# A change to a kernel

A Trainium2 kernel in Tile for eight cores. Each change is traced through the code before it is run; then its result is given, and at the end why.

## The inputs

From the reference program:

~~~python
kernel_name = 'mk_audio_tower_d1_tok_audfeat768_r4_4eade9'
~~~

The reference program's inputs, by name, type and shape, before any split over the cores:

~~~text
x: bfloat16 [128, 125, 192]
L0_tok_gamma: bfloat16 [192]
L0_tok_beta: bfloat16 [192]
L0_tok_w: bfloat16 [192]
L0_tok_b: bfloat16 [1]
L0_attn_w_qkv: bfloat16 [192, 2304]
L0_attn_w_out: bfloat16 [768, 192]
L0_attn_b_out: bfloat16 [192]
L0_ffn_shared_gate: bfloat16 [192, 384]
L0_ffn_shared_up: bfloat16 [192, 384]
L0_ffn_shared_down: bfloat16 [384, 192]
L0_ffn_routed_gate: bfloat16 [3, 192, 384]
L0_ffn_routed_up: bfloat16 [3, 192, 384]
L0_ffn_routed_down: bfloat16 [3, 384, 192]
L0_ffn_router_w: bfloat16 [192, 3]
L0_ffn_routing_bias: bfloat16 [3]
~~~

## The kernel

This version passes the check below.

~~~python
import numpy as np
import ml_dtypes
from contextlib import ExitStack
import concourse.bass as bass
import concourse.tile as tile
from concourse import mybir
BF = mybir.dt.bfloat16
F32 = mybir.dt.float32
I32 = mybir.dt.int32
ACT = mybir.ActivationFunctionType
ALU = mybir.AluOpType
AX = mybir.AxisListType
ET = mybir.EngineType
NB, NT, KP, D = 16, 125, 87, 192
H, DH, E, I = 12, 64, 3, 384
HP = H // 2
INNER = H * DH
GB = 4
NG = NB // GB
GT = GB * KP
CH = 116
NCH = GT // CH
EPS = 1e-5
BIG = 1e26
TAB = "exp_and_others"
TAB0 = "natural_log_exp_and_others"
def input_shard_spec():
    return {"x": (("core_a", "core_b", "hbm"), None, None)}
def kernel(tc, ins, outs):
    nc = tc.nc
    out = outs[0]
    x = ins["x"]
    ident_np = np.eye(128, dtype=np.float32).astype(ml_dtypes.bfloat16)
    iota_np = np.broadcast_to(np.arange(KP, dtype=np.float32), (128, KP)).astype(ml_dtypes.bfloat16)
    cb_np = np.concatenate([ident_np, iota_np], axis=1)
    tri_np = np.where(np.arange(NT)[None, :] < np.arange(128)[:, None], -1e-30, 0.0).astype(np.float32)
    cb_d = nc.inline_tensor(np.ascontiguousarray(cb_np), name="cbf")
    tri_d = nc.inline_tensor(tri_np, name="ctri")
    with ExitStack() as es:
        cp = es.enter_context(tc.sbuf_pool(name="const", bufs=1))
        wk = es.enter_context(tc.sbuf_pool(name="work", bufs=2))
        pp = es.enter_context(tc.psum_pool(name="ps", bufs=8))
        es.enter_context(tc.manual_schedule(engines={ET.PE, ET.Activation, ET.DVE, ET.Pool}))
        TT = nc.vector.tensor_tensor
        STT = nc.vector.scalar_tensor_tensor
        TS = nc.vector.tensor_scalar
        MM = nc.tensor.matmul
        def ps(dtype=F32):
            return pp.tile([128, 512 if dtype == F32 else 1024], dtype, name="bank", tag="bank")
        dma = nc.sync.dma_start
        cb = cp.tile([128, 128 + KP], BF, name="cb")
        tri = cp.tile([128, NT], F32, name="tri")
        x_sb = cp.tile([128, NB, D], BF, name="x_sb")
        gb = cp.tile([128, 3, D], BF, name="gb")
        b0 = cp.tile([128, 1], BF, name="b0")
        xv = x[:, :, :].rearrange("b n d -> n b d")
        def load_x(g):
            dma(out=x_sb[:NT, g * GB:(g + 1) * GB, :], in_=xv[:, g * GB:(g + 1) * GB, :])
        load_x(0)
        dma(out=gb[:, 0, :], in_=ins["L0_tok_gamma"][:].partition_broadcast(128))
        dma(out=gb[:, 1, :], in_=ins["L0_tok_w"][:].partition_broadcast(128))
        dma(out=cb[:, :], in_=cb_d[:, :])
        dma(out=tri[:, :], in_=tri_d[:, :])
        dma(out=gb[:, 2, :], in_=ins["L0_tok_beta"][:].partition_broadcast(128))
        dma(out=b0[:, :], in_=ins["L0_tok_b"][:].partition_broadcast(128))
        wqkv = cp.tile([128, 2, 3 * INNER], BF, name="wqkv")
        dma(out=wqkv[:, 0, :], in_=ins["L0_attn_w_qkv"][0:128, :])
        dma(out=wqkv[64:128, 1, :], in_=ins["L0_attn_w_qkv"][128:192, :])
        load_x(1)
        load_x(2)
        load_x(3)
        ident = cb[:, 0:128]
        iota = cb[:, 128:128 + KP]
        dma(out=x_sb[NT:NT + 1, :, :], in_=ins["L0_attn_b_out"][:].partition_broadcast(NB).unsqueeze(0))
        wo = cp.tile([128, HP, D], BF, name="wo")
        dma(out=wo[:, :, :], in_=ins["L0_attn_w_out"][:, :].rearrange("(a p) d -> p a d", p=128))
        rw = cp.tile([128, 3, E], BF, name="rw")
        rwd = ins["L0_ffn_router_w"]
        dma(out=rw[:, 0, :], in_=rwd[0:128, :])
        dma(out=rw[0:64, 1, :], in_=rwd[128:192, :])
        dma(out=rw[64:128, 1, :], in_=rwd[0:64, :])
        dma(out=rw[:, 2, :], in_=rwd[64:192, :])
        rb = cp.tile([128, E], BF, name="rb")
        dma(out=rb[:, :], in_=ins["L0_ffn_routing_bias"][:].partition_broadcast(128))
        wgu = cp.tile([128, 2, 2, 4, I], BF, name="wgu")
        for j, nm in enumerate(("gate", "up")):
            s = ins["L0_ffn_shared_" + nm]
            r = ins["L0_ffn_routed_" + nm]
            dma(out=wgu[:, 0, j, 0, :], in_=s[0:128, :])
            dma(out=wgu[0:64, 1, j, 0, :], in_=s[128:192, :])
            dma(out=wgu[:, 0, j, 1:4, :], in_=r[:, 0:128, :].rearrange("e k i -> k e i"))
            dma(out=wgu[0:64, 1, j, 1:4, :], in_=r[:, 128:192, :].rearrange("e k i -> k e i"))
        wd = cp.tile([128, 4, 3, D], BF, name="wd")
        dma(out=wd[:, 0, :, :], in_=ins["L0_ffn_shared_down"][:, :].rearrange("(a p) d -> p a d", p=128))
        dma(out=wd[:, 1:4, :, :].rearrange("p e a d -> p (e a) d"),
            in_=ins["L0_ffn_routed_down"][:, :, :].rearrange("e (a p) d -> p (e a) d", p=128))
        ones = cp.tile([128, 1], BF, name="ones")
        P = cp.tile([128, NB, 2 * CH + KP], BF, name="P")
        V1 = [cp.tile([128, GB, H, DH + 1], BF, name=f"V{i}") for i in range(2)]
        zz = cp.tile([128, NB, 2, H], F32, name="zz")
        fl = cp.tile([128, 1], F32, name="fl")
        epst = cp.tile([128, 1], F32, name="epst")
        nc.gpsimd.memset(epst[:, :], EPS)
        mhalf = cp.tile([128, GB], F32, name="mhalf")
        nmr = cp.tile([128, GB], F32, name="nmr")
        nc.gpsimd.memset(mhalf[:, :], -0.5)
        nc.gpsimd.memset(P[96:128, 0:GB, CH:CH + KP], 1.0)
        nc.vector.memset(wqkv[0:64, 1, :], 0.0)
        nc.vector.memset(V1[0][:, :, :, DH:], 1.0)
        nc.vector.memset(P[:, :, 0:CH], 0.0)
        nc.gpsimd.memset(P[96:128, GB:2 * GB, CH:CH + KP], 1.0)
        nc.gpsimd.memset(V1[1][:, :, :, DH:], 1.0)
        nc.gpsimd.memset(ones[:, :], 1.0)
        nc.gpsimd.memset(fl[:, :], 0.0)
        nc.gpsimd.memset(P[:, 0:GB, CH + KP:], 0.0)
        nc.gpsimd.memset(P[96:128, 2 * GB:, CH:CH + KP], 1.0)
        def fills():
            nc.gpsimd.memset(P[:, GB:, CH + KP:], 0.0)
            nc.gpsimd.memset(wgu[64:128, 1, :, :, :].bitcast(F32), 0.0)
            nc.gpsimd.tensor_scalar(out=wd[:].rearrange("p e a d -> p (e a d)"),
                                    in0=wd[:].rearrange("p e a d -> p (e a d)"), scalar1=0.5, scalar2=None, op0=ALU.mult)
        nc.scalar.preload_act_table_set(TAB0)
        gw = cp.tile([128, D], F32, name="gw")
        junk = cp.tile([128, 2, D], F32, name="junk")
        gsum = cp.tile([128, 1], F32, name="gsum")
        bsum = cp.tile([128, 1], F32, name="bsum")
        csum = cp.tile([128, 1], F32, name="csum")
        xn = cp.tile([128, NB, D], BF, name="xn")
        rank = cp.tile([128, NB], F32, name="rank")
        sc = cp.tile([128, NB], F32, name="sc")
        rstd = cp.tile([128, NB], F32, name="rstd")
        mv = cp.tile([128, NB, 2], F32, name="mv")
        G = [dict() for _ in range(NG)]
        def rsqrt(o, var, tmp):
            nc.gpsimd.tensor_scalar(out=tmp, in0=var, scalar1=EPS, scalar2=None, op0=ALU.add)
            nc.gpsimd.tensor_tensor(out=o, in0=tmp, in1=mhalf[:o.shape[0], 0:o.shape[1]], op=ALU.pow)
        ticks = [0]
        due = {}
        def defer(d, f):
            due.setdefault(ticks[0] + d, []).append(f)
        def run(fs):
            for f in fs:
                ticks[0] += 1
                for q in due.pop(ticks[0], []):
                    q()
                f()
        def flush():
            while due:
                ticks[0] += 1
                for q in due.pop(ticks[0], []):
                    q()
        def sel_a(g):
            bs = range(g * GB, (g + 1) * GB)
            gs = slice(g * GB, (g + 1) * GB)
            n = NT
            dot = wk.tile([128, GB], F32, name="dot")
            st = wk.tile([128, GB, 6], F32, name="st")
            t = wk.tile([128, 6, GB], F32, name="tsm")
            s3 = wk.tile([128, 3, GB], BF, name="s3")
            G[g]["s3"] = s3
            mean, var = mv[:n, gs, 0], mv[:n, gs, 1]
            for i, b in enumerate(bs):
                nc.vector.bn_stats(out=st[:n, i, :], in_=x_sb[:n, b, :])
                if i > 0:
                    nc.vector.bn_aggr(out=mv[:n, b - 1, :], in_=st[:n, i - 1, :])
            if g == 0:
                STT(out=gw[:], in0=gb[:, 0, :], scalar=1.0, in1=gb[:, 1, :], op0=ALU.mult, op1=ALU.mult, accum_out=gsum[:])
            nc.vector.bn_aggr(out=mv[:n, bs[-1], :], in_=st[:n, GB - 1, :])
            if g == 0:
                nc.scalar.activation(out=t[:n, 5], in_=var, func=ACT.Ln, bias=epst[:n, 0:1])
                nc.scalar.activation(out=t[:n, 0], in_=t[:n, 5], func=ACT.Exp, scale=-0.5)
                nc.scalar.preload_act_table_set(TAB)
            else:
                TS(out=t[:n, 5], in0=var, scalar1=EPS, scalar2=None, op0=ALU.add)
                ib = wk.tile([128, GB], I32, name="ib")
                TS(out=ib[:n], in0=t[:n, 5].bitcast(I32), scalar1=1, scalar2=None, op0=ALU.arith_shift_right)
                TS(out=t[:n, 0].bitcast(I32), in0=ib[:n], scalar1=-1, scalar2=0x5f375a86, op0=ALU.mult, op1=ALU.add)
                for _ in range(2):
                    TT(out=t[:n, 1], in0=t[:n, 0], in1=t[:n, 0], op=ALU.mult)
                    STT(out=t[:n, 2], in0=t[:n, 1], scalar=-0.5, in1=t[:n, 5], op0=ALU.mult, op1=ALU.mult)
                    STT(out=t[:n, 0], in0=t[:n, 2], scalar=1.5, in1=t[:n, 0], op0=ALU.add, op1=ALU.mult)
            for i, b in enumerate(bs):
                STT(out=junk[:n, i % 2], in0=x_sb[:n, b, :], scalar=1.0, in1=gw[:n], op0=ALU.mult, op1=ALU.mult,
                    accum_out=dot[:n, i:i + 1])
                if g == 0 and i == 0:
                    TS(out=gsum[:], in0=gsum[:], scalar1=-1.0, scalar2=None, op0=ALU.mult)
            def rest():
                TT(out=t[:n, 1], in0=t[:n, 0], in1=t[:n, 0], op=ALU.mult)
                STT(out=t[:n, 2], in0=var, scalar=EPS, in1=t[:n, 1], op0=ALU.add, op1=ALU.mult)
                TS(out=t[:n, 2], in0=t[:n, 2], scalar1=-0.5, scalar2=1.5, op0=ALU.mult, op1=ALU.add)
                TT(out=rstd[:n, gs], in0=t[:n, 0], in1=t[:n, 2], op=ALU.mult)
                STT(out=t[:n, 3], in0=mean, scalar=gsum[:n, 0:1], in1=dot[:n, :], op0=ALU.mult, op1=ALU.add)
                if g == 0:
                    STT(out=nmr[:n], in0=mean, scalar=-1.0, in1=rstd[:n, gs], op0=ALU.mult, op1=ALU.mult)
                    STT(out=junk[:, 0], in0=gb[:, 2, :], scalar=1.0, in1=gb[:, 1, :], op0=ALU.mult, op1=ALU.mult,
                        accum_out=bsum[:])
                    TT(out=csum[:], in0=bsum[:], in1=b0[:], op=ALU.add)
                TT(out=t[:n, 4], in0=t[:n, 3], in1=rstd[:n, gs], op=ALU.mult)
                TS(out=sc[:n, gs], in0=t[:n, 4], scalar1=csum[:n, 0:1], scalar2=None, op0=ALU.add)
                nc.vector.tensor_copy(out=s3[:n, 0], in_=sc[:n, gs])
                TT(out=t[:n, 5], in0=sc[:n, gs], in1=s3[:n, 0], op=ALU.subtract)
                nc.vector.tensor_copy(out=s3[:n, 1], in_=t[:n, 5])
                TT(out=s3[:n, 2], in0=t[:n, 5], in1=s3[:n, 1], op=ALU.subtract)
                for i, b in enumerate(bs):
                    if g == 0:
                        nc.scalar.activation(out=xn[:n, b, :], in_=x_sb[:n, b, :], func=ACT.Identity,
                                             scale=rstd[:n, b:b + 1], bias=nmr[:n, i:i + 1])
                    else:
                        nc.gpsimd.tensor_scalar(out=xn[:n, b, :], in0=x_sb[:n, b, :], scalar1=mv[:n, b, 0:1],
                                                scalar2=rstd[:n, b:b + 1], op0=ALU.subtract, op1=ALU.mult)
            rest()
        def sel_b(g):
            bs = range(g * GB, (g + 1) * GB)
            n = NT
            s3 = G[g]["s3"]
            srow = ps()
            for i, b in enumerate(bs):
                for k in range(3):
                    MM(srow[:n, i * n:(i + 1) * n], lhsT=s3[:n, k, i:i + 1].to_broadcast([n, n]),
                       rhs=ident[:n, :n], start=(k == 0), stop=(k == 2))
            jk = wk.tile([128, NT], BF, name="jk")
            for i, b in enumerate(bs):
                STT(out=jk[:n], in0=srow[:n, i * n:(i + 1) * n], scalar=sc[:n, b:b + 1], in1=tri[:n],
                    op0=ALU.subtract, op1=ALU.is_gt, accum_out=rank[:n, b:b + 1])
                TS(out=P[:n, b, CH:CH + KP], in0=iota[:n], scalar1=rank[:n, b:b + 1], scalar2=None, op0=ALU.is_equal)
        def sel_c(g):
            n = NT
            G[g]["xnT"] = xnT = wk.tile([128, 2, GT], BF, name="xnT")
            for k in range(2):
                gx = ps()
                for i in range(GB):
                    b = g * GB + i
                    MM(gx[:, i * KP:(i + 1) * KP], lhsT=xn[:n, b, k * 64:k * 64 + 128], rhs=P[:n, b, CH:CH + KP],
                       start=True, stop=True)
                if k == 0 or g > 0:
                    nc.scalar.copy(out=xnT[:, k, :], in_=gx[:, 0:GT])
                else:
                    nc.vector.tensor_copy(out=xnT[:, k, :], in_=gx[:, 0:GT])
        def alloc_qkv(g):
            G[g]["qT"] = wk.tile([128, HP, GT], BF, name="qT")
            G[g]["kT"] = wk.tile([128, HP, GT], BF, name="kT")
            G[g]["oT"] = wk.tile([128, HP, GT], BF, name="oT")
        def qk_unit(g, p):
            xnT = G[g]["xnT"]
            for j in range(2):
                t = ps()
                e0 = j * INNER + p * 128
                for k in range(2):
                    MM(t[:, 0:GT], lhsT=wqkv[:, k, e0:e0 + 128], rhs=xnT[:, k, :], start=(k == 0), stop=(k == 1))
                if j == 0:
                    nc.scalar.copy(out=G[g]["qT"][:, p, :], in_=t[:, 0:GT])
                else:
                    (nc.scalar.copy if p % 2 else nc.vector.tensor_copy)(out=G[g]["kT"][:, p, :], in_=t[:, 0:GT])
        def v_unit(g, b):
            xnT = G[g]["xnT"]
            bs = slice(b * KP, (b + 1) * KP)
            for j in range(2):
                t = ps()
                e0 = 2 * INNER + j * 384
                for k in range(2):
                    MM(t[:KP, 0:384], lhsT=xnT[:, k, bs], rhs=wqkv[:, k, e0:e0 + 384], start=(k == 0), stop=(k == 1))
                nc.scalar.copy(out=V1[g % 2][:KP, b, j * 6:(j + 1) * 6, 0:DH],
                               in_=t[:KP, 0:384].rearrange("p (h d) -> p h d", h=6))
        def qkv_units(g):
            alloc_qkv(g)
            return [lambda p=p: qk_unit(g, p) for p in range(HP)] + [lambda b=b: v_unit(g, b) for b in range(GB)]
        def at_r(g, u, mx=False):
            qT, kT = G[g]["qT"], G[g]["kT"]
            b, hf = divmod(u, 2)
            bs = slice(b * KP, (b + 1) * KP)
            w = 3 * KP
            def scores(T, a, bb, start):
                for j in range(3):
                    for par in range(2):
                        r = slice(par * 64, par * 64 + 64)
                        MM(T[par][:KP, j * KP:(j + 1) * KP], lhsT=a[r, hf * 3 + j, bs], rhs=bb[r, hf * 3 + j, bs],
                           start=start, stop=True, skip_group_check=not start)
            if mx:
                S = [ps(), ps()]
                scores(S, qT, kT, True)
                nm = wk.tile([128, 2, 3], BF, name="nm", bufs=1)
                for par in range(2):
                    nc.vector.tensor_reduce(out=nm[:KP, par], in_=S[par][:KP, 0:w].rearrange("p (j m) -> p j m", j=3),
                                            axis=AX.X, op=ALU.max, negate=True)
            T = [ps(), ps()]
            if mx:
                for par in range(2):
                    for j in range(3):
                        MM(T[par][:KP, j * KP:(j + 1) * KP], lhsT=nm[:KP, par, j:j + 1].to_broadcast([KP, KP]),
                           rhs=ident[:KP, :KP], start=(j == 0), stop=False, skip_group_check=True)
            scores(T, kT, qT, not mx)
            at = wk.tile([128, 2, w], BF, name="at", bufs=4)
            for par in range(2):
                nc.scalar.activation(out=at[:KP, par, :], in_=T[par][:KP, 0:w], func=ACT.Exp, scale=DH ** -0.5)
            G[g]["at", u] = at
        def at_c(g, u):
            at = G[g]["at", u]
            b, hf = divmod(u, 2)
            O = ps()
            for j in range(3):
                for par in range(2):
                    i = 2 * j + par
                    MM(O[:KP, i * (DH + 1):(i + 1) * (DH + 1)], lhsT=at[:KP, par, j * KP:(j + 1) * KP],
                       rhs=V1[g % 2][:KP, b, hf * 6 + i, :], start=True, stop=True)
            if hf == 0:
                G[g]["o", b] = wk.tile([128, H, DH], BF, name="o", bufs=3)
            Ov = O[:KP, 0:6 * (DH + 1)].rearrange("p (h d) -> p h d", h=6)
            hs = slice(hf * 6, hf * 6 + 6)
            z = zz[:KP, g * GB + b, :, hs]
            nc.vector.tensor_copy(out=z[:, 0], in_=Ov[:, :, DH])
            nc.vector.reciprocal(out=z[:, 1], in_=z[:, 0])
            TT(out=G[g]["o", b][:KP, hs, :], in0=Ov[:, :, 0:DH], in1=z[:, 1].unsqueeze(2).to_broadcast([KP, 6, DH]), op=ALU.mult)
        def at_x(g, b):
            o = G[g]["o", b]
            tp = ps(BF)
            for p in range(HP):
                nc.tensor.transpose(tp[:, p * 88:p * 88 + KP], in_=o[:KP, 2 * p:2 * p + 2, :].rearrange("p h d -> p (h d)"),
                                    identity=ident[:KP, :KP])
            nc.scalar.copy(out=G[g]["oT"][:, :, b * KP:(b + 1) * KP], in_=tp[:, 0:HP * 88].rearrange("p (a n) -> p a n", a=HP)[:, :, 0:KP])
        def alloc_ffn(g):
            G[g]["h"] = wk.tile([128, NCH, D], F32, name="h")
            G[g]["hn"] = wk.tile([128, NCH, 2 * D], BF, name="hn", bufs=1)
            G[g]["hnT"] = wk.tile([128, 3, GT], BF, name="hnT")
            G[g]["lp"] = None
        def wout(g, c):
            n = CH
            hp = ps()
            hs = hp[:n, 0:D]
            t0 = g * GT + c * CH
            bl = list(range(t0 // KP, (t0 + CH - 1) // KP + 1))
            for i, b in enumerate(bl):
                o = CH + t0 - b * KP
                MM(hs, lhsT=P[:NT + 1, b, o:o + CH], rhs=x_sb[:NT + 1, b, :], start=(i == 0), stop=False)
            for p in range(HP):
                MM(hs, lhsT=G[g]["oT"][:, p, c * CH:(c + 1) * CH], rhs=wo[:, p, :], start=False, stop=(p == HP - 1))
            st = wk.tile([128, 6], F32, name="st2")
            nc.vector.bn_stats(out=st[:n, :], in_=hs)
            nc.scalar.copy(out=G[g]["h"][:n, c, :], in_=hs)
            m2 = wk.tile([128, 4], F32, name="m2", bufs=3)
            nc.vector.bn_aggr(out=m2[:n, 0:2], in_=st[:n, :])
            rsqrt(m2[:n, 2:3], m2[:n, 1:2], m2[:n, 3:4])
            G[g]["m2", c] = m2
        def ln_a(g, c):
            n = CH
            h, m2 = G[g]["h"], G[g]["m2", c]
            hf = wk.tile([128, D], F32, name="hf", bufs=3)
            TS(out=hf[:n, :], in0=h[:n, c, :], scalar1=m2[:n, 0:1], scalar2=m2[:n, 2:3], op0=ALU.subtract, op1=ALU.mult)
            G[g]["hf", c] = hf
        def ln_b(g, c):
            n = CH
            hn, hf = G[g]["hn"], G[g]["hf", c]
            nc.scalar.copy(out=hn[:n, c, 0:D], in_=hf[:n])
            nc.gpsimd.tensor_tensor(out=hn[:n, c, D:], in0=hf[:n], in1=hn[:n, c, 0:D], op=ALU.subtract)
        def tr(g, c):
            n = CH
            hn, hnT = G[g]["hn"], G[g]["hnT"]
            tp = ps(BF)
            for k in range(3):
                nc.tensor.transpose(tp[:, k * CH:(k + 1) * CH], in_=hn[:n, c, k * 128:(k + 1) * 128], identity=ident[:n, :n])
            nc.scalar.copy(out=hnT[:, :, c * CH:(c + 1) * CH], in_=tp[:, 0:3 * CH].rearrange("p (k n) -> p k n", k=3))
        def router(g):
            n = CH
            hnT = G[g]["hnT"]
            lp = ps()
            for c in range(NCH):
                for k in range(3):
                    MM(lp[:n, c * E:(c + 1) * E], lhsT=hnT[:, k, c * CH:(c + 1) * CH], rhs=rw[:, k, :],
                       start=(k == 0), stop=(k == 2))
            r = wk.tile([128, 4, NCH, E], F32, name="r")
            m = wk.tile([128, 2, NCH, 1], F32, name="m")
            TT(out=r[:n, 0], in0=lp[:n, 0:NCH * E].rearrange("p (c e) -> p c e", c=NCH),
               in1=rb[:n].unsqueeze(1).to_broadcast([n, NCH, E]), op=ALU.add)
            nc.scalar.activation(out=r[:n, 1], in_=r[:n, 0], func=ACT.Exp, scale=-1.0)
            G[g]["cw"] = cw = wk.tile([128, NCH, E], F32, name="cw")
            def rest():
                TS(out=r[:n, 1], in0=r[:n, 1], scalar1=1.0, scalar2=None, op0=ALU.add)
                nc.vector.reciprocal(out=r[:n, 0], in_=r[:n, 1])
                nc.vector.tensor_reduce(out=m[:n, 0], in_=r[:n, 0], axis=AX.X, op=ALU.min)
                TT(out=r[:n, 1], in0=r[:n, 0], in1=m[:n, 0].to_broadcast([n, NCH, E]), op=ALU.not_equal)
                TT(out=m[:n, 1], in0=r[:n, 1, :, 1:2], in1=r[:n, 1, :, 2:3], op=ALU.mult)
                kp = r[:n, 2]
                TS(out=kp[:, :, 0:1], in0=m[:n, 1], scalar1=-1.0, scalar2=1.0, op0=ALU.mult, op1=ALU.add)
                STT(out=kp[:, :, 1:2], in0=m[:n, 1], scalar=1.0, in1=r[:n, 1, :, 2:3], op0=ALU.add, op1=ALU.subtract)
                nc.vector.tensor_copy(out=kp[:, :, 2:3], in_=r[:n, 1, :, 2:3])
                TT(out=r[:n, 1], in0=kp, in1=r[:n, 0], op=ALU.mult)
                nc.vector.tensor_reduce(out=m[:n, 0], in_=r[:n, 1], axis=AX.X, op=ALU.add)
                nc.vector.reciprocal(out=m[:n, 1], in_=m[:n, 0])
                TT(out=cw[:n], in0=r[:n, 1], in1=m[:n, 1].to_broadcast([n, NCH, E]), op=ALU.mult)
            defer(1, rest)
        def gu_units(g):
            G[g]["hT"] = hT = wk.tile([128, 4, 3, GT], BF, name="hT")
            hnT = G[g]["hnT"]
            def unit(e, it):
                q = []
                for j in range(2):
                    q.append(ps())
                    for k in range(2):
                        MM(q[j][:, 0:GT], lhsT=wgu[:, k, j, e, it * 128:(it + 1) * 128], rhs=hnT[:, k, :],
                           start=(k == 0), stop=(k == 1))
                th = wk.tile([128, GT], F32, name="th", bufs=3)
                sg = wk.tile([128, GT], BF, name="sg", bufs=3)
                nc.scalar.activation(out=th[:], in_=q[0][:, 0:GT], func=ACT.Tanh, scale=0.5)
                pool = (e * 3 + it) % 3 > 0
                if pool:
                    us = wk.tile([128, GT], BF, name="us", bufs=3)
                    nc.scalar.copy(out=us[:], in_=q[1][:, 0:GT])
                def rest():
                    STT(out=sg[:], in0=th[:], scalar=1.0, in1=q[0][:, 0:GT], op0=ALU.add, op1=ALU.mult)
                    if pool:
                        TT(out=hT[:, e, it, :], in0=us[:], in1=sg[:], op=ALU.mult)
                    else:
                        TT(out=hT[:, e, it, :], in0=q[1][:, 0:GT], in1=sg[:], op=ALU.mult)
                defer(1, rest)
            return [lambda e=e, it=it: unit(e, it) for e in range(4) for it in range(3)]
        def dn_units(g, last=False):
            hT, h, cw = G[g]["hT"], G[g]["h"], G[g]["cw"]
            n = CH
            y = wk.tile([128, NCH, D + 2], BF, name="y")
            def unit(c):
                dn = [ps(), ps()]
                for e in range(4):
                    for it in range(3):
                        MM(dn[e // 2][:n, (e % 2) * D:(e % 2 + 1) * D], lhsT=hT[:, e, it, c * CH:(c + 1) * CH],
                           rhs=wd[:, e, it, :], start=(it == 0), stop=(it == 2))
                a = wk.tile([128, D], F32, name="a")
                TT(out=a[:n], in0=dn[0][:n, 0:D], in1=h[:n, c, :], op=ALU.add)
                for e in range(1, 4):
                    STT(out=(y[:n, c, 0:D] if e == 3 else a[:n]), in0=dn[e // 2][:n, (e % 2) * D:(e % 2 + 1) * D],
                        scalar=cw[:n, c, e - 1:e], in1=a[:n], op0=ALU.mult, op1=ALU.add)
            us = [lambda c=c: unit(c) for c in range(NCH)]
            if last:
                return send3(g, y, us)
            return us + [lambda: send(g, y)]
        def flag(y):
            am = wk.tile([128, 1], F32, name="am", bufs=1)
            nc.vector.tensor_reduce(out=am[:KP], in_=zz[:KP].rearrange("p b a h -> p (b a h)"), axis=AX.X, op=ALU.max)
            TS(out=fl[:KP], in0=am[:KP], scalar1=BIG, scalar2=0.0, op0=ALU.is_lt, op1=ALU.is_equal)
            nc.vector.tensor_copy(out=y[:CH, 0, D:], in_=fl[:CH].to_broadcast([CH, 2]))
        ov = out[:, :, :].rearrange("b k d -> (b k) d").rearrange("(r g c p) d -> g c p r d", r=8, g=NG, c=NCH)
        def send(g, y):
            ev = [wk.tile([128, 8, D + 2], BF, name=f"ev{c}") for c in range(NCH)]
            es2 = ExitStack()
            cc = es2.enter_context(tc.collective(replica_groups=[list(range(8))],
                                                 shared_outs=[e[:CH, :, 0:D] for e in ev], sems=1))
            (recv,) = cc.sems
            inc = 0
            for c in range(NCH):
                inc += cc.remote_dma_broadcast_einops(ev[c][:CH, :, 0:D], y[:CH, c, 0:D], remote_sem=recv,
                                                      repeat="R p f -> S p R f")
            def rest():
                cc.wait_inc(recv, inc, acquire=[e[:CH, :, 0:D] for e in ev])
                es2.close()
                for c in range(NCH):
                    dma(out=ov[g, c], in_=ev[c][:CH, :, 0:D])
            defer(5, rest)
        def send3(g, y, us):
            ev = G[g]["ev"] = [wk.tile([128, 8, D + 2], BF, name=f"ev{c}") for c in range(NCH)]
            es2 = ExitStack()
            w = [D + 2, D, D]
            cc = []
            def first():
                flag(y)
                cc.append(es2.enter_context(tc.collective(replica_groups=[list(range(8))],
                                                          shared_outs=[ev[c][:CH, :, 0:w[c]] for c in range(NCH)], sems=NCH)))
            def one(c):
                us[c]()
                cc[0].remote_dma_broadcast_einops(ev[c][:CH, :, 0:w[c]], y[:CH, c, 0:w[c]], remote_sem=cc[0].sems[c],
                                                  repeat="R p f -> S p R f")
            def last():
                for c in range(NCH):
                    cc[0].wait_inc(cc[0].sems[c], 16, acquire=[ev[c][:CH, :, 0:w[c]]])
                    dma(out=ov[g, c], in_=ev[c][:CH, :, 0:D])
                es2.close()
            return [first] + [lambda c=c: one(c) for c in range(NCH)] + [last]
        def tail_steps(g, mx=False):
            alloc_ffn(g)
            R = lambda u: at_r(g, u, mx)
            C = lambda u: at_c(g, u)
            X = lambda b: at_x(g, b)
            W = lambda c: wout(g, c)
            A = lambda c: ln_a(g, c)
            B = lambda c: ln_b(g, c)
            Tr = lambda c: tr(g, c)
            seq = [
                (R, 0, R, 1), (C, 0, R, 2), (C, 1, R, 3), (C, 2, R, 4), (X, 0, C, 3, R, 5), (C, 4, R, 6),
                (X, 1, C, 5, R, 7), (W, 0, C, 6), (X, 2, C, 7), (A, 0, W, 1), (B, 0, X, 3), (A, 1),
                (B, 1, Tr, 0, W, 2), (), (Tr, 1, A, 2), (B, 2), (), (Tr, 2), (lambda _: router(g), 0)]
            def step(st):
                for i in range(0, len(st), 2):
                    st[i](st[i + 1])
            return [lambda st=st: step(st) for st in seq]
        def merge(a, b):
            na, nb = len(a), len(b)
            j = 0
            r = []
            for i, f in enumerate(a):
                r.append(f)
                while j < nb and (j + 1) * na <= (i + 1) * nb:
                    r.append(b[j])
                    j += 1
            return r + b[j:]
        sel_a(0)
        sel_b(0)
        sel_c(0)
        q0 = qkv_units(0)
        run([lambda: sel_a(1)] + q0[:7] + [lambda: (sel_b(1), fills())] + q0[7:] + [lambda: sel_c(1)])
        for g in range(NG):
            pre = [lambda: sel_a(g + 2)] if g + 2 < NG else []
            mid = [lambda: sel_b(g + 2)] if g + 2 < NG else []
            post = [lambda: sel_c(g + 2)] if g + 2 < NG else []
            gu = gu_units(g - 1) if g > 0 else []
            dn = dn_units(g - 1) if g > 0 else []
            qk = qkv_units(g + 1) if g + 1 < NG else [lambda: None] * 4
            fill = gu[:3] + pre + gu[3:] + qk[:3] + dn + mid + qk[3:] + post
            run(merge(tail_steps(g), fill))
        run(gu_units(NG - 1) + [lambda: None])
        run(dn_units(NG - 1, True))
        flush()
        bp = ps()
        MM(bp[:1, 0:8], lhsT=ones[:CH, 0:1], rhs=G[NG - 1]["ev"][0][:CH, :, D:D + 1].rearrange("p r o -> p (r o)"),
           start=True, stop=True)
        bad = cp.tile([1, 1], mybir.dt.int32, name="bad")
        nbf = cp.tile([1, 1], F32, name="nbf")
        nc.vector.tensor_reduce(out=nbf[:], in_=bp[:1, 0:8], axis=AX.X, op=ALU.add)
        nc.vector.tensor_copy(out=bad[:], in_=nbf[:])
        nbad = nc.values_load(bad[:1, :1], min_val=0, max_val=8 * 128)
        with tc.If(nbad > 0):
            for g in range(NG):
                sel_c(g)
                for stage in (qkv_units, lambda g: tail_steps(g, True), gu_units, dn_units):
                    run(stage(g))
                    flush()
~~~

## The check

Each version is built for the chip and then run in the instruction-level simulator with its race detector on. The run must end, and the outputs must be finite and agree with the reference within bounds. A version can fail by a data race, a semaphore race, a deadlock, NaN or inf, wrong values, a read of memory that it has not written, or a refusal by the build. The simulator fills memory that was never written with NaN and refuses most reads of bytes that still belong to an earlier tile. Tile gives a tile its slot at its first write; tiles of one tag take their slots in the order in which the code first writes them, while other ready work may be reordered; a deadlock over slots is found when the kernel is built. The race detector takes semaphore waits and drains, with what follows from them, as order. Queue order serves between TensorE's matmuls and transposes, except in the row-tile case below; on another engine it does not order a compute instruction's write after an earlier compute instruction's read, whatever the distance. It also counts as data races, when nothing orders them, two engines on one PSUM bank and 32-partition quadrant, reads included; two matmuls from different row tiles of one tiling mode into one bank and quadrant; and two Pool instructions in which different Q7 cores both read or both write the same 16 partitions, the cores being counted from each operand's start partition. A wait on an engine's compute instruction covers its earlier compute instructions. Most reads of SBUF or PSUM bytes last written under another tensor's name are refused, padding included.

## Change 1, to the kernel above

~~~diff
--- before.py
+++ after.py
@@ -63,10 +63,10 @@
         dma(out=tri[:, :], in_=tri_d[:, :])
         dma(out=gb[:, 2, :], in_=ins["L0_tok_beta"][:].partition_broadcast(128))
         dma(out=b0[:, :], in_=ins["L0_tok_b"][:].partition_broadcast(128))
+        load_x(1)
         wqkv = cp.tile([128, 2, 3 * INNER], BF, name="wqkv")
         dma(out=wqkv[:, 0, :], in_=ins["L0_attn_w_qkv"][0:128, :])
         dma(out=wqkv[64:128, 1, :], in_=ins["L0_attn_w_qkv"][128:192, :])
-        load_x(1)
         load_x(2)
         load_x(3)
         ident = cb[:, 0:128]
@@ -97,12 +97,13 @@
         ones = cp.tile([128, 1], BF, name="ones")
         P = cp.tile([128, NB, 2 * CH + KP], BF, name="P")
         V1 = [cp.tile([128, GB, H, DH + 1], BF, name=f"V{i}") for i in range(2)]
-        zz = cp.tile([128, NB, 2, H], F32, name="zz")
+        zz = cp.tile([128, NB, H], F32, name="zz")
+        am = cp.tile([128, 4], F32, name="am")
         fl = cp.tile([128, 1], F32, name="fl")
         epst = cp.tile([128, 1], F32, name="epst")
         nc.gpsimd.memset(epst[:, :], EPS)
         mhalf = cp.tile([128, GB], F32, name="mhalf")
-        nmr = cp.tile([128, GB], F32, name="nmr")
+        nmr = cp.tile([128, NB], F32, name="nmr")
         nc.gpsimd.memset(mhalf[:, :], -0.5)
         nc.gpsimd.memset(P[96:128, 0:GB, CH:CH + KP], 1.0)
         nc.vector.memset(wqkv[0:64, 1, :], 0.0)
@@ -117,8 +118,6 @@
         def fills():
             nc.gpsimd.memset(P[:, GB:, CH + KP:], 0.0)
             nc.gpsimd.memset(wgu[64:128, 1, :, :, :].bitcast(F32), 0.0)
-            nc.gpsimd.tensor_scalar(out=wd[:].rearrange("p e a d -> p (e a d)"),
-                                    in0=wd[:].rearrange("p e a d -> p (e a d)"), scalar1=0.5, scalar2=None, op0=ALU.mult)
         nc.scalar.preload_act_table_set(TAB0)
         gw = cp.tile([128, D], F32, name="gw")
         junk = cp.tile([128, 2, D], F32, name="junk")
@@ -144,71 +143,113 @@
                 for q in due.pop(ticks[0], []):
                     q()
                 f()
+        def chain(fs, first=1, per=1):
+            for i, f in enumerate(fs):
+                defer(first + i // per, f)
         def flush():
             while due:
                 ticks[0] += 1
                 for q in due.pop(ticks[0], []):
                     q()
-        def sel_a(g):
+        def sel_a(g, per=1):
             bs = range(g * GB, (g + 1) * GB)
             gs = slice(g * GB, (g + 1) * GB)
             n = NT
             dot = wk.tile([128, GB], F32, name="dot")
             st = wk.tile([128, GB, 6], F32, name="st")
             t = wk.tile([128, 6, GB], F32, name="tsm")
+            ib = wk.tile([128, GB], I32, name="ib")
             s3 = wk.tile([128, 3, GB], BF, name="s3")
             G[g]["s3"] = s3
             mean, var = mv[:n, gs, 0], mv[:n, gs, 1]
-            for i, b in enumerate(bs):
-                nc.vector.bn_stats(out=st[:n, i, :], in_=x_sb[:n, b, :])
-                if i > 0:
-                    nc.vector.bn_aggr(out=mv[:n, b - 1, :], in_=st[:n, i - 1, :])
-            if g == 0:
-                STT(out=gw[:], in0=gb[:, 0, :], scalar=1.0, in1=gb[:, 1, :], op0=ALU.mult, op1=ALU.mult, accum_out=gsum[:])
-            nc.vector.bn_aggr(out=mv[:n, bs[-1], :], in_=st[:n, GB - 1, :])
-            if g == 0:
-                nc.scalar.activation(out=t[:n, 5], in_=var, func=ACT.Ln, bias=epst[:n, 0:1])
-                nc.scalar.activation(out=t[:n, 0], in_=t[:n, 5], func=ACT.Exp, scale=-0.5)
-                nc.scalar.preload_act_table_set(TAB)
-            else:
-                TS(out=t[:n, 5], in0=var, scalar1=EPS, scalar2=None, op0=ALU.add)
-                ib = wk.tile([128, GB], I32, name="ib")
-                TS(out=ib[:n], in0=t[:n, 5].bitcast(I32), scalar1=1, scalar2=None, op0=ALU.arith_shift_right)
-                TS(out=t[:n, 0].bitcast(I32), in0=ib[:n], scalar1=-1, scalar2=0x5f375a86, op0=ALU.mult, op1=ALU.add)
-                for _ in range(2):
-                    TT(out=t[:n, 1], in0=t[:n, 0], in1=t[:n, 0], op=ALU.mult)
-                    STT(out=t[:n, 2], in0=t[:n, 1], scalar=-0.5, in1=t[:n, 5], op0=ALU.mult, op1=ALU.mult)
-                    STT(out=t[:n, 0], in0=t[:n, 2], scalar=1.5, in1=t[:n, 0], op0=ALU.add, op1=ALU.mult)
-            for i, b in enumerate(bs):
-                STT(out=junk[:n, i % 2], in0=x_sb[:n, b, :], scalar=1.0, in1=gw[:n], op0=ALU.mult, op1=ALU.mult,
+            y, y2, a, u, r, v = (t[:n, i] for i in range(6))
+            def bn(i):
+                nc.vector.bn_stats(out=st[:n, i, :], in_=x_sb[:n, bs[i], :])
+            def ag(i):
+                nc.vector.bn_aggr(out=mv[:n, bs[i], :], in_=st[:n, i, :])
+            def dt(i):
+                STT(out=junk[:n, i % 2], in0=x_sb[:n, bs[i], :], scalar=1.0, in1=gw[:n], op0=ALU.mult, op1=ALU.mult,
                     accum_out=dot[:n, i:i + 1])
-                if g == 0 and i == 0:
-                    TS(out=gsum[:], in0=gsum[:], scalar1=-1.0, scalar2=None, op0=ALU.mult)
-            def rest():
-                TT(out=t[:n, 1], in0=t[:n, 0], in1=t[:n, 0], op=ALU.mult)
-                STT(out=t[:n, 2], in0=var, scalar=EPS, in1=t[:n, 1], op0=ALU.add, op1=ALU.mult)
-                TS(out=t[:n, 2], in0=t[:n, 2], scalar1=-0.5, scalar2=1.5, op0=ALU.mult, op1=ALU.add)
-                TT(out=rstd[:n, gs], in0=t[:n, 0], in1=t[:n, 2], op=ALU.mult)
-                STT(out=t[:n, 3], in0=mean, scalar=gsum[:n, 0:1], in1=dot[:n, :], op0=ALU.mult, op1=ALU.add)
-                if g == 0:
-                    STT(out=nmr[:n], in0=mean, scalar=-1.0, in1=rstd[:n, gs], op0=ALU.mult, op1=ALU.mult)
-                    STT(out=junk[:, 0], in0=gb[:, 2, :], scalar=1.0, in1=gb[:, 1, :], op0=ALU.mult, op1=ALU.mult,
-                        accum_out=bsum[:])
-                    TT(out=csum[:], in0=bsum[:], in1=b0[:], op=ALU.add)
-                TT(out=t[:n, 4], in0=t[:n, 3], in1=rstd[:n, gs], op=ALU.mult)
-                TS(out=sc[:n, gs], in0=t[:n, 4], scalar1=csum[:n, 0:1], scalar2=None, op0=ALU.add)
-                nc.vector.tensor_copy(out=s3[:n, 0], in_=sc[:n, gs])
-                TT(out=t[:n, 5], in0=sc[:n, gs], in1=s3[:n, 0], op=ALU.subtract)
-                nc.vector.tensor_copy(out=s3[:n, 1], in_=t[:n, 5])
-                TT(out=s3[:n, 2], in0=t[:n, 5], in1=s3[:n, 1], op=ALU.subtract)
-                for i, b in enumerate(bs):
+            def acts():
+                nc.scalar.activation(out=v, in_=var, func=ACT.Ln, bias=epst[:n, 0:1])
+                nc.scalar.activation(out=y, in_=v, func=ACT.Exp, scale=-0.5)
+            def sq():
+                TT(out=y2, in0=y, in1=y, op=ALU.mult)
+            def vy():
+                STT(out=a, in0=var, scalar=EPS, in1=y2, op0=ALU.add, op1=ALU.mult)
+            def wf():
+                TS(out=a, in0=a, scalar1=-0.5, scalar2=1.5, op0=ALU.mult, op1=ALU.add)
+            def yw():
+                TT(out=y, in0=y, in1=a, op=ALU.mult)
+            def shift():
+                TS(out=ib[:n], in0=v.bitcast(I32), scalar1=1, scalar2=None, op0=ALU.arith_shift_right)
+            def magic():
+                TS(out=y.bitcast(I32), in0=ib[:n], scalar1=-1, scalar2=0x5f375a86, op0=ALU.mult, op1=ALU.add)
+            def ve():
+                TS(out=v, in0=var, scalar1=EPS, scalar2=None, op0=ALU.add)
+            def cen():
+                STT(out=u, in0=mean, scalar=gsum[:n, 0:1], in1=dot[:n, :], op0=ALU.mult, op1=ALU.add)
+            def uy():
+                TT(out=u, in0=u, in1=y, op=ALU.mult)
+            def fin():
+                TT(out=r, in0=u, in1=a, op=ALU.mult)
+            def rs():
+                TT(out=rstd[:n, gs], in0=y, in1=a, op=ALU.mult)
+            def nm():
+                STT(out=nmr[:n, gs], in0=mean, scalar=-1.0, in1=rstd[:n, gs], op0=ALU.mult, op1=ALU.mult)
+            def sc1():
+                TS(out=s3[:n, 0], in0=r, scalar1=csum[:n, 0:1], scalar2=None, op0=ALU.add)
+                TS(out=sc[:n, gs], in0=r, scalar1=csum[:n, 0:1], scalar2=None, op0=ALU.add)
+            def sc2():
+                TT(out=s3[:n, 1], in0=sc[:n, gs], in1=s3[:n, 0], op=ALU.subtract)
+                TT(out=v, in0=sc[:n, gs], in1=s3[:n, 0], op=ALU.subtract)
+            def sc3():
+                TT(out=s3[:n, 2], in0=v, in1=s3[:n, 1], op=ALU.subtract)
+            def norm():
+                for b in bs:
                     if g == 0:
                         nc.scalar.activation(out=xn[:n, b, :], in_=x_sb[:n, b, :], func=ACT.Identity,
-                                             scale=rstd[:n, b:b + 1], bias=nmr[:n, i:i + 1])
+                                             scale=rstd[:n, b:b + 1], bias=nmr[:n, b:b + 1])
                     else:
-                        nc.gpsimd.tensor_scalar(out=xn[:n, b, :], in0=x_sb[:n, b, :], scalar1=mv[:n, b, 0:1],
-                                                scalar2=rstd[:n, b:b + 1], op0=ALU.subtract, op1=ALU.mult)
-            rest()
+                        nc.gpsimd.tensor_scalar(out=xn[:n, b, :], in0=x_sb[:n, b, :], scalar1=rstd[:n, b:b + 1],
+                                                scalar2=nmr[:n, b:b + 1], op0=ALU.mult, op1=ALU.add)
+            if g == 0:
+                for i in range(GB):
+                    bn(i)
+                    if i > 0:
+                        ag(i - 1)
+                STT(out=gw[:], in0=gb[:, 0, :], scalar=1.0, in1=gb[:, 1, :], op0=ALU.mult, op1=ALU.mult, accum_out=gsum[:])
+                ag(GB - 1)
+                acts()
+                STT(out=junk[:, 0], in0=gb[:, 2, :], scalar=1.0, in1=gb[:, 1, :], op0=ALU.mult, op1=ALU.mult,
+                    accum_out=bsum[:])
+                TS(out=gsum[:], in0=gsum[:], scalar1=-1.0, scalar2=None, op0=ALU.mult)
+                dt(0)
+                TT(out=csum[:], in0=bsum[:], in1=b0[:], op=ALU.add)
+                dt(1)
+                sq()
+                dt(2)
+                vy()
+                dt(3)
+                wf()
+                cen()
+                rs()
+                uy()
+                nm()
+                fin()
+                norm()
+                sc1()
+                sc2()
+                sc3()
+                return
+            fs = [lambda: bn(0), lambda: bn(1), lambda: (ag(0), bn(2)), lambda: (ag(1), bn(3)), lambda: (ag(2), dt(0)),
+                  lambda: (ag(3), dt(1))]
+            if g == 1:
+                fs += [lambda: (acts(), nc.scalar.preload_act_table_set(TAB), dt(2)), lambda: dt(3)]
+            else:
+                fs += [lambda: (ve(), dt(2)), shift, lambda: (dt(3), magic()), sq, vy, wf, yw, cen, sq, vy, wf, yw]
+            fs += [lambda: (sq(), cen()), vy, lambda: (wf(), uy()), lambda: (rs(), fin()), nm, lambda: (sc1(), norm()), sc2, sc3]
+            chain(fs, per=per)
         def sel_b(g):
             bs = range(g * GB, (g + 1) * GB)
             n = NT
@@ -218,11 +259,17 @@
                 for k in range(3):
                     MM(srow[:n, i * n:(i + 1) * n], lhsT=s3[:n, k, i:i + 1].to_broadcast([n, n]),
                        rhs=ident[:n, :n], start=(k == 0), stop=(k == 2))
-            jk = wk.tile([128, NT], BF, name="jk")
+            jk = wk.tile([128, 2, NT], BF, name="jk")
+            def rk(b, i):
+                STT(out=jk[:n, i % 2], in0=srow[:n, i * n:(i + 1) * n], scalar=sc[:n, b:b + 1], in1=tri[:n],
+                    op0=ALU.subtract, op1=ALU.is_gt, accum_out=rank[:n, b:b + 1])
+            def oh(b):
+                TS(out=P[:n, b, CH:CH + KP], in0=iota[:n], scalar1=rank[:n, b:b + 1], scalar2=None, op0=ALU.is_equal)
             for i, b in enumerate(bs):
-                STT(out=jk[:n], in0=srow[:n, i * n:(i + 1) * n], scalar=sc[:n, b:b + 1], in1=tri[:n],
-                    op0=ALU.subtract, op1=ALU.is_gt, accum_out=rank[:n, b:b + 1])
-                TS(out=P[:n, b, CH:CH + KP], in0=iota[:n], scalar1=rank[:n, b:b + 1], scalar2=None, op0=ALU.is_equal)
+                rk(b, i)
+                if i > 0:
+                    oh(b - 1)
+            oh(bs[-1])
         def sel_c(g):
             n = NT
             G[g]["xnT"] = xnT = wk.tile([128, 2, GT], BF, name="xnT")
@@ -306,10 +353,10 @@
                 G[g]["o", b] = wk.tile([128, H, DH], BF, name="o", bufs=3)
             Ov = O[:KP, 0:6 * (DH + 1)].rearrange("p (h d) -> p h d", h=6)
             hs = slice(hf * 6, hf * 6 + 6)
-            z = zz[:KP, g * GB + b, :, hs]
-            nc.vector.tensor_copy(out=z[:, 0], in_=Ov[:, :, DH])
-            nc.vector.reciprocal(out=z[:, 1], in_=z[:, 0])
-            TT(out=G[g]["o", b][:KP, hs, :], in0=Ov[:, :, 0:DH], in1=z[:, 1].unsqueeze(2).to_broadcast([KP, 6, DH]), op=ALU.mult)
+            z = zz[:KP, g * GB + b, hs]
+            nc.vector.reciprocal(out=z, in_=Ov[:, :, DH])
+            ob = G[g]["o", b]
+            defer(1, lambda: TT(out=ob[:KP, hs, :], in0=Ov[:, :, 0:DH], in1=z.unsqueeze(2).to_broadcast([KP, 6, DH]), op=ALU.mult))
         def at_x(g, b):
             o = G[g]["o", b]
             tp = ps(BF)
@@ -337,9 +384,11 @@
             nc.vector.bn_stats(out=st[:n, :], in_=hs)
             nc.scalar.copy(out=G[g]["h"][:n, c, :], in_=hs)
             m2 = wk.tile([128, 4], F32, name="m2", bufs=3)
-            nc.vector.bn_aggr(out=m2[:n, 0:2], in_=st[:n, :])
-            rsqrt(m2[:n, 2:3], m2[:n, 1:2], m2[:n, 3:4])
+            def stat():
+                nc.vector.bn_aggr(out=m2[:n, 0:2], in_=st[:n, :])
+                rsqrt(m2[:n, 2:3], m2[:n, 1:2], m2[:n, 3:4])
             G[g]["m2", c] = m2
+            chain([stat, lambda: None, lambda: None, lambda: ln_a(g, c), lambda: ln_b(g, c)])
         def ln_a(g, c):
             n = CH
             h, m2 = G[g]["h"], G[g]["m2", c]
@@ -372,21 +421,21 @@
                in1=rb[:n].unsqueeze(1).to_broadcast([n, NCH, E]), op=ALU.add)
             nc.scalar.activation(out=r[:n, 1], in_=r[:n, 0], func=ACT.Exp, scale=-1.0)
             G[g]["cw"] = cw = wk.tile([128, NCH, E], F32, name="cw")
-            def rest():
-                TS(out=r[:n, 1], in0=r[:n, 1], scalar1=1.0, scalar2=None, op0=ALU.add)
-                nc.vector.reciprocal(out=r[:n, 0], in_=r[:n, 1])
-                nc.vector.tensor_reduce(out=m[:n, 0], in_=r[:n, 0], axis=AX.X, op=ALU.min)
-                TT(out=r[:n, 1], in0=r[:n, 0], in1=m[:n, 0].to_broadcast([n, NCH, E]), op=ALU.not_equal)
-                TT(out=m[:n, 1], in0=r[:n, 1, :, 1:2], in1=r[:n, 1, :, 2:3], op=ALU.mult)
-                kp = r[:n, 2]
-                TS(out=kp[:, :, 0:1], in0=m[:n, 1], scalar1=-1.0, scalar2=1.0, op0=ALU.mult, op1=ALU.add)
-                STT(out=kp[:, :, 1:2], in0=m[:n, 1], scalar=1.0, in1=r[:n, 1, :, 2:3], op0=ALU.add, op1=ALU.subtract)
-                nc.vector.tensor_copy(out=kp[:, :, 2:3], in_=r[:n, 1, :, 2:3])
-                TT(out=r[:n, 1], in0=kp, in1=r[:n, 0], op=ALU.mult)
-                nc.vector.tensor_reduce(out=m[:n, 0], in_=r[:n, 1], axis=AX.X, op=ALU.add)
-                nc.vector.reciprocal(out=m[:n, 1], in_=m[:n, 0])
-                TT(out=cw[:n], in0=r[:n, 1], in1=m[:n, 1].to_broadcast([n, NCH, E]), op=ALU.mult)
-            defer(1, rest)
+            kp = r[:n, 2]
+            chain([
+                lambda: TS(out=r[:n, 1], in0=r[:n, 1], scalar1=1.0, scalar2=None, op0=ALU.add),
+                lambda: nc.vector.reciprocal(out=r[:n, 0], in_=r[:n, 1]),
+                lambda: nc.vector.tensor_reduce(out=m[:n, 0], in_=r[:n, 0], axis=AX.X, op=ALU.min),
+                lambda: TT(out=r[:n, 1], in0=r[:n, 0], in1=m[:n, 0].to_broadcast([n, NCH, E]), op=ALU.not_equal),
+                lambda: TT(out=m[:n, 1], in0=r[:n, 1, :, 1:2], in1=r[:n, 1, :, 2:3], op=ALU.mult),
+                lambda: (TS(out=kp[:, :, 0:1], in0=m[:n, 1], scalar1=-1.0, scalar2=1.0, op0=ALU.mult, op1=ALU.add),
+                         STT(out=kp[:, :, 1:2], in0=m[:n, 1], scalar=1.0, in1=r[:n, 1, :, 2:3], op0=ALU.add, op1=ALU.subtract),
+                         nc.vector.tensor_copy(out=kp[:, :, 2:3], in_=r[:n, 1, :, 2:3])),
+                lambda: TT(out=r[:n, 1], in0=kp, in1=r[:n, 0], op=ALU.mult),
+                lambda: nc.vector.tensor_reduce(out=m[:n, 0], in_=r[:n, 1], axis=AX.X, op=ALU.add),
+                lambda: nc.vector.reciprocal(out=m[:n, 1], in_=m[:n, 0]),
+                lambda: TS(out=r[:n, 3], in0=r[:n, 1], scalar1=0.5, scalar2=None, op0=ALU.mult),
+                lambda: TT(out=cw[:n], in0=r[:n, 3], in1=m[:n, 1].to_broadcast([n, NCH, E]), op=ALU.mult)])
         def gu_units(g):
             G[g]["hT"] = hT = wk.tile([128, 4, 3, GT], BF, name="hT")
             hnT = G[g]["hnT"]
@@ -404,13 +453,13 @@
                 if pool:
                     us = wk.tile([128, GT], BF, name="us", bufs=3)
                     nc.scalar.copy(out=us[:], in_=q[1][:, 0:GT])
-                def rest():
-                    STT(out=sg[:], in0=th[:], scalar=1.0, in1=q[0][:, 0:GT], op0=ALU.add, op1=ALU.mult)
+                def fin():
                     if pool:
                         TT(out=hT[:, e, it, :], in0=us[:], in1=sg[:], op=ALU.mult)
                     else:
                         TT(out=hT[:, e, it, :], in0=q[1][:, 0:GT], in1=sg[:], op=ALU.mult)
-                defer(1, rest)
+                defer(1, lambda: STT(out=sg[:], in0=th[:], scalar=1.0, in1=q[0][:, 0:GT], op0=ALU.add, op1=ALU.mult))
+                defer(2, fin)
             return [lambda e=e, it=it: unit(e, it) for e in range(4) for it in range(3)]
         def dn_units(g, last=False):
             hT, h, cw = G[g]["hT"], G[g]["h"], G[g]["cw"]
@@ -422,19 +471,30 @@
                     for it in range(3):
                         MM(dn[e // 2][:n, (e % 2) * D:(e % 2 + 1) * D], lhsT=hT[:, e, it, c * CH:(c + 1) * CH],
                            rhs=wd[:, e, it, :], start=(it == 0), stop=(it == 2))
-                a = wk.tile([128, D], F32, name="a")
-                TT(out=a[:n], in0=dn[0][:n, 0:D], in1=h[:n, c, :], op=ALU.add)
-                for e in range(1, 4):
+                a = wk.tile([128, D], F32, name="a", bufs=4)
+                def acc(e):
                     STT(out=(y[:n, c, 0:D] if e == 3 else a[:n]), in0=dn[e // 2][:n, (e % 2) * D:(e % 2 + 1) * D],
-                        scalar=cw[:n, c, e - 1:e], in1=a[:n], op0=ALU.mult, op1=ALU.add)
+                        scalar=(cw[:n, c, e - 1:e] if e else 0.5), in1=(a[:n] if e else h[:n, c, :]),
+                        op0=ALU.mult, op1=ALU.add)
+                acc(0)
+                if last:
+                    for e in range(1, 4):
+                        acc(e)
+                else:
+                    for e in range(1, 4):
+                        defer(e, lambda e=e: acc(e))
             us = [lambda c=c: unit(c) for c in range(NCH)]
             if last:
                 return send3(g, y, us)
-            return us + [lambda: send(g, y)]
+            return us + [lambda: defer(4, lambda: send(g, y))]
         def flag(y):
-            am = wk.tile([128, 1], F32, name="am", bufs=1)
-            nc.vector.tensor_reduce(out=am[:KP], in_=zz[:KP].rearrange("p b a h -> p (b a h)"), axis=AX.X, op=ALU.max)
-            TS(out=fl[:KP], in0=am[:KP], scalar1=BIG, scalar2=0.0, op0=ALU.is_lt, op1=ALU.is_equal)
+            zf = zz[:KP].rearrange("p b h -> p (b h)")
+            nc.vector.tensor_reduce(out=am[:KP, 0:1], in_=zf, axis=AX.X, op=ALU.max)
+            nc.vector.tensor_reduce(out=am[:KP, 1:2], in_=zf, axis=AX.X, op=ALU.min)
+            TS(out=am[:KP, 2:3], in0=am[:KP, 0:1], scalar1=BIG, scalar2=None, op0=ALU.is_lt)
+            TS(out=am[:KP, 3:4], in0=am[:KP, 1:2], scalar1=1.0 / BIG, scalar2=None, op0=ALU.is_gt)
+            TT(out=am[:KP, 2:3], in0=am[:KP, 2:3], in1=am[:KP, 3:4], op=ALU.mult)
+            TS(out=fl[:KP], in0=am[:KP, 2:3], scalar1=-1.0, scalar2=1.0, op0=ALU.mult, op1=ALU.add)
             nc.vector.tensor_copy(out=y[:CH, 0, D:], in_=fl[:CH].to_broadcast([CH, 2]))
         ov = out[:, :, :].rearrange("b k d -> (b k) d").rearrange("(r g c p) d -> g c p r d", r=8, g=NG, c=NCH)
         def send(g, y):
@@ -478,13 +538,11 @@
             C = lambda u: at_c(g, u)
             X = lambda b: at_x(g, b)
             W = lambda c: wout(g, c)
-            A = lambda c: ln_a(g, c)
-            B = lambda c: ln_b(g, c)
             Tr = lambda c: tr(g, c)
             seq = [
                 (R, 0, R, 1), (C, 0, R, 2), (C, 1, R, 3), (C, 2, R, 4), (X, 0, C, 3, R, 5), (C, 4, R, 6),
-                (X, 1, C, 5, R, 7), (W, 0, C, 6), (X, 2, C, 7), (A, 0, W, 1), (B, 0, X, 3), (A, 1),
-                (B, 1, Tr, 0, W, 2), (), (Tr, 1, A, 2), (B, 2), (), (Tr, 2), (lambda _: router(g), 0)]
+                (X, 1, C, 5, R, 7), (W, 0, C, 6), (X, 2, C, 7), (W, 1), (X, 3), (Tr, 0), (W, 2), (Tr, 1), (), (), (),
+                (Tr, 2), (lambda _: router(g), 0)]
             def step(st):
                 for i in range(0, len(st), 2):
                     st[i](st[i + 1])
@@ -503,7 +561,7 @@
         sel_b(0)
         sel_c(0)
         q0 = qkv_units(0)
-        run([lambda: sel_a(1)] + q0[:7] + [lambda: (sel_b(1), fills())] + q0[7:] + [lambda: sel_c(1)])
+        run([lambda: sel_a(1, 2)] + q0[:7] + [lambda: None, lambda: sel_b(1)] + q0[7:] + [lambda: sel_c(1), fills])
         for g in range(NG):
             pre = [lambda: sel_a(g + 2)] if g + 2 < NG else []
             mid = [lambda: sel_b(g + 2)] if g + 2 < NG else []
@@ -511,9 +569,9 @@
             gu = gu_units(g - 1) if g > 0 else []
             dn = dn_units(g - 1) if g > 0 else []
             qk = qkv_units(g + 1) if g + 1 < NG else [lambda: None] * 4
-            fill = gu[:3] + pre + gu[3:] + qk[:3] + dn + mid + qk[3:] + post
+            fill = pre + gu + qk[:3] + dn + qk[3:8] + mid + qk[8:] + post
             run(merge(tail_steps(g), fill))
-        run(gu_units(NG - 1) + [lambda: None])
+        run(gu_units(NG - 1) + [lambda: None] * 2)
         run(dn_units(NG - 1, True))
         flush()
         bp = ps()
@@ -527,6 +585,6 @@
         with tc.If(nbad > 0):
             for g in range(NG):
                 sel_c(g)
-                for stage in (qkv_units, lambda g: tail_steps(g, True), gu_units, dn_units):
+                for stage in (qkv_units, lambda g: merge(tail_steps(g, True), [lambda: None] * 40), gu_units, dn_units):
                     run(stage(g))
                     flush()
~~~

### Trace

1. The hunks, in order.
- `load_x(1)` is issued before the `wqkv` loads.
- `zz` loses an axis, `am` becomes a const tile `[128, 4]`, and `nmr` grows to NB columns.
- `fills` loses the 0.5 scaling of `wd`.
- `chain` is new: item i is deferred to tick `first + i // per`.
- `sel_a` is rewritten. Group 0 runs inline, while later groups defer everything, including the writes of `s3`, `sc`, `rstd`, `nmr` and `xn`.
- `sel_b` gets a two-row `jk` and staggers rank against one-hot.
- `at_c` takes the reciprocal straight from PSUM and defers the product by one tick.
- `wout` defers its statistics, `ln_a` and `ln_b`.
- `router` becomes a chain of 11 items with a 0.5 factor.
- `gu_units` splits its tail over two ticks. `dn_units` defers `acc(1..3)`, and `send` is delayed.
- `flag` is rewritten over reciprocals.
- `tail_steps` has a new sequence. The startup `run`, `fill` and fallback lists change.

2. The loads, and the 0.5. The move of `load_x(1)` changes only the order of loads into disjoint rows. Down weights were halved before; now `acc(0)` multiplies the shared expert by 0.5, and `r[:n, 3]` halves the routed weights before `cw`. Here `r` has four rows, so index 3 exists. The arithmetic agrees with the old one.

3. The startup tick count. `run` increments the tick, pops what is due, then calls the item. `sel_a(1, 2)` runs at tick 1. For g == 1 the list has 6 + 2 + 8 = 16 items; with per = 2 the last pair lands at tick 1 + 1 + 7 = 9. `q0[:7]` takes ticks 2..8, `lambda: None` takes 9, and `sel_b(1)` runs at 10. Are all three parts of `s3` written by then? Yes: `sc3` is popped at tick 9. `sel_c(1)` at 14 also follows `norm`. `fills` comes at 15, still ahead of `wout(1)` and `gu_units(0)`, the first readers of its zeros in the main loop.

4. The main loop, g = 0. `sel_a(g + 2)` is `sel_a(2)` with per = 1. Its list is
- 6 items up to `(ag(3), dt(1))`,
- 12 from `(ve(), dt(2))` to the second `yw`,
- 8 from `(sq(), cen())` to `sc3`,
so 26 items at delays 1..26. `(sc1(), norm())` is index 23, delay 24; `sc2` has delay 25; `sc3` has delay 26.

5. When does `sel_b(2)` run? `tail_steps(0)` has 6 + 11 + 2 = 19 steps. The empty tuples count, because each yields a lambda. With no `gu` or `dn`, `fill = pre + gu + qk[:3] + dn + qk[3:8] + mid + qk[8:] + post` has 1 + 3 + 5 + 1 + 2 + 1 = 13 entries. `qk` itself is HP + GB = 10 long. So `pre` is b[0], `mid` is b[9] and `post` is b[12].

6. The merge by hand. b[j] goes in once `(j + 1) * na <= (i + 1) * nb`, with na = 19 and nb = 13.
- b[0]: 19 <= 13(i + 1) needs i + 1 = 2, so `sel_a(2)` is the third item, tick T + 3.
- b[9]: 190 <= 13(i + 1) needs i + 1 = 15, so `sel_b(2)` comes after 15 steps and 9 fills: the 25th item, tick T + 25.
- b[12]: after all 19 steps, the 32nd item.

The distance from `sel_a(2)` to `sel_b(2)` is 22 ticks.

7. What has been traced at T + 25? The pop happens before the item, so delays up to 22 are done, index 21: `(rs(), fin())`. Index 22 (`nm`) is due at T + 26, `sc1` at T + 27, `sc2` at T + 28 and `sc3` at T + 29. `sel_b(2)` nevertheless emits
`MM(srow[:n, i * n:(i + 1) * n], lhsT=s3[:n, k, i:i + 1].to_broadcast([n, n]), ...)`
and `rk`, which takes `scalar=sc[:n, b:b + 1]` for b = 8..11. The only writers of this `s3` tile are `sc1`, `sc2` and `sc3`; the only writer of `sc[:n, 8:12]` is `sc1`.

8. Could an earlier write or a scheduler reorder rescue it? `s3` is a fresh `wk.tile` made inside `sel_a(2)`, and a slot is given at the first write, which is traced after this read. `sc` is a const tile whose columns 8..11 no earlier code writes; `sel_a(0)` and `sel_a(1)` cover 0..7. Dependencies follow the order of the code, so the later write becomes a write after a read and cannot be moved ahead of it. The late binding of `g` is harmless, since the lambdas run inside the same loop trip. Nothing closes the suspicion: the read of `s3` precedes every write of it.

9. Later trips. At g = 1 the fill has 1 + 12 + 3 + 4 + 5 + 1 + 2 + 1 = 29 entries. `sel_a(3)` is at item 2. `sel_b(3)` is b[25], 494 <= 29(i + 1), i + 1 = 18, item 44. That is 42 ticks against 26, so that group is in order. The fault belongs to the trip without `gu` and `dn`.

10. The `wout` chain at g = 0: `ln_b` has delay 5. W0 is step 8 with floor(91/19) = 4 fills before it, item 12; Tr0 is step 12 with 7, item 19. W1 and Tr1 are items 16 and 22. W2 and Tr2 are items 21 and 29. Each gap is at least 6, so `hn` is written before each transpose.

11. `at_c`'s deferred product: C1 is in step 3, with its product one tick later; X0 is in step 5. C7 is in step 9 and X3 in step 11. The product precedes each transpose. `ob`, `hs`, `z` and `Ov` are locals of each call. The reciprocal reads `Ov` from PSUM on VectorE, which the Trainium skill's PSUM page allows.

12. `gu` and `dn`: `fin` at delay 2 reads `sg` written at delay 1. The two `lambda: None` after the last `gu_units` let the last `hT` write be traced before `dn_units(3, True)`. `send` is deferred by 4 after the final `dn` unit, beyond `acc(3)`. In `flag`, `fl` is 1 when either bound fails, and `zz[:KP]` is fully written by then.

13. Weighing. Steps 4 to 8 give one certain fault, fixed by tick arithmetic on every schedule: `sel_b(2)` reads `s3` and `sc[:, 8:12]` four ticks before their chain ends. The first read met is the matmul's `lhsT` on a tile with no write behind it. NaN would follow only if the read were let through, and a refusal while building is possible for a tile with no slot. The forecast is a read of memory never written.

Verdict before the run: it reads memory that it has not written, or goes out of bounds (chance of passing: 4 in 100).

### Result

The version read memory that it had not written, or went out of bounds.

~~~text
concourse.bass_interp.WorkerFailure: Worker process crashed during simulation: 1 (exit code 1), 2 (exit code 1), 3 (exit code 1), 4 (exit code 1), 5 (exit code 1), 6 (exit code 1), 7 (exit code 1), 8 (exit code 1)
Worker 1 raised RuntimeError: Attempt to read data for sbuf tensor s3_463 (id: 66) accessed memory that's potentially conflicting with
- s3_182 (line 162, id: 40)
(The other workers' errors are in this exception's `raised`, and on stderr.)
~~~

## Trying a fix

Step 7 found this fault. `s3_463` is group 2's `s3`; `s3_182` is likely group 0's, whose slot it reuses in the two-buffer pool. `sel_b(2)` reads it four ticks too early. Pairing the chain's items in that trip alone supplies the time and keeps the new order.

~~~diff
--- before.py
+++ after.py
@@ -564,5 +564,5 @@
         run([lambda: sel_a(1, 2)] + q0[:7] + [lambda: None, lambda: sel_b(1)] + q0[7:] + [lambda: sel_c(1), fills])
         for g in range(NG):
-            pre = [lambda: sel_a(g + 2)] if g + 2 < NG else []
+            pre = [lambda: sel_a(g + 2, 2 if g == 0 else 1)] if g + 2 < NG else []
             mid = [lambda: sel_b(g + 2)] if g + 2 < NG else []
             post = [lambda: sel_c(g + 2)] if g + 2 < NG else []
~~~

The 26 items of group 2 now take delays 1 to 13, so `sc3` is traced at T + 16, nine ticks before `sel_b(2)` at T + 25. Group 3 keeps 42 ticks for 26. No tile or buffer is added, and the PSUM order stays. The remaining risk is a fault that the early crash hid, in the split tails, the deferred sends or the fallback; the recount of their distances shows none. Chance of passing: 86 in 100.

The patched version passed the check.

The run confirms that pairing the items closes the fault, and no second fault showed; the patched version was not run on a chip. It is a cure: every write of group 2's `s3` and `sc` columns is now traced before `sel_b(2)`. It gives up the one-item-per-tick spacing of group 2's VectorE chain. Group 3 needs no change. The split tails and deferred sends passed only together, so no run proves any of them alone.

## Why change 1 failed

The rule comes from the code: a `defer`red write is traced only when its tick is popped, so a consumer that `run` calls earlier is traced before it, and Tile orders by the code as traced. In the kernel before the change, `sel_a` called `rest()` inline, so `s3` and `sc` were complete before `sel_b`.

A chip would be harmed too. The matmul would take whatever the slot holds, likely group 0's scores, and `rk` would subtract `sc` columns 8 to 11 that nothing has written, giving wrong ranks.

The trace in hindsight. The forecast and the cause were right, and steps 4 to 8 decided it. The gap of 42 ticks in step 9 also recounts, and the patched version leaves that trip at `per=1`. The "disjoint rows" of step 2 is wrong wording: `load_x(1)` moves ahead of the two `wqkv` loads only, which fill another tile, and the `load_x` calls share rows `:NT` and differ in their `b` slices.

The result settles the doubt left in step 13 between NaN, a build refusal and a refused read: the kernel built, and the simulator refused the read as conflicting with an older `s3` tile. The trace named no second fault, and the run of the patched version showed none.

To carry over. When a change turns inline work into a tick-deferred chain, compare the delay of the last write that the consumer needs with the ticks between producer and consumer in every trip of the merge, above all the trip with the shortest fill list.
